# A change to a kernel

A Trainium2 kernel in raw Bass. Each change is traced through the code before it is run; then its result is given, and at the end why.

## The inputs

From the reference program:

~~~python
kernel_name = 'mk_perceiver_d1_seqx_r4_7b1e54'
~~~

The reference program's inputs, by name, type and shape:

~~~text
x: float32 [32, 32, 256]
ctx_1024: float32 [32, 257, 256]
mask_1x1xSxS2_ik1: int32 [1, 1, 32, 257]
L0_xattn_Wq: float32 [256, 256]
L0_xattn_bq: float32 [256]
L0_xattn_Wk: float32 [256, 256]
L0_xattn_bk: float32 [256]
L0_xattn_Wv: float32 [256, 256]
L0_xattn_bv: float32 [256]
L0_xattn_Wo: float32 [256, 256]
L0_xattn_bo: float32 [256]
L0_attn_W_Q: float32 [256, 256]
L0_attn_W_K: float32 [256, 256]
L0_attn_W_V: float32 [256, 256]
L0_attn_W_O: float32 [256, 256]
L0_ffn_router_w: float32 [256, 8]
L0_ffn_w0_kernel: float32 [8, 256, 1368]
L0_ffn_w1_kernel: float32 [8, 256, 1368]
L0_ffn_wo_kernel: float32 [8, 1368, 256]
~~~

## The kernel

This version passes the check below. Parts that the changes do not touch are left out, as marked.

~~~python
from contextlib import ExitStack
import concourse.bass as bass
from concourse import mybir
F32 = mybir.dt.float32
F32R = mybir.dt.float32r
I32 = mybir.dt.int32
ALU = mybir.AluOpType
ACT = mybir.ActivationFunctionType
X = mybir.AxisListType.X
P = 128
B, S, D = 32, 32, 256
SC = 257
NH, DH = 16, 16
KH = D // P
BT = P // S
TT = B // BT
HG = P // S
G = NH // HG
E, CAP = 8, 32
HF = 1368
HT = -(-HF // P)
SL = TT * CAP
WF = 3
SP_ = SL // P
EPS = 1e-5
RW, RH = 4, 3
EQ = 4
NT = EQ * HT
MASKED = -1e20
NC_ = 128 + 128 + 16 + 8 + 8 + 32 + 4 + 8 + 8 + 256
def constants():
    import numpy as np
    p = np.arange(P)
    ident = np.eye(P)
    before = (p[:, None] < p[None, :])
    freq = np.float32(10000.0) ** (np.float32(-2.0) * np.arange(DH // 2, dtype=np.float32) / np.float32(DH))
    angle = (p % S).astype(np.float32)[:, None] * freq
    cos, sin = np.cos(angle), np.sin(angle)
    causal = np.where(np.arange(S)[None, :] <= (p % S)[:, None], 0.0, -1e30)
    block = (p % 64)[:, None] // DH == np.arange(HG)
    expert = np.broadcast_to(np.arange(E) - E, (P, E))
    first_slot = np.broadcast_to(CAP * np.arange(E), (P, E))
    slot = np.broadcast_to(np.arange(E * CAP), (P, E * CAP))
    parts = [ident, before, np.repeat(cos, 2, 1), sin, -sin, causal, block, expert, first_slot, slot]
    table = np.concatenate([np.asarray(t, np.float32) for t in parts], 1)
    assert table.shape == (P, NC_)
    return table
def build(nc, x, ctx_in, mask, weights, xbq, xbk, xbv, xbo, router, w0, w1, wo, table, out):
    with ExitStack() as stack:
        program(nc, stack, x, ctx_in, mask, weights, xbq, xbk, xbv, xbo, router, w0, w1, wo, table, out)
def program(nc, stack, x, ctx_in, mask, weights, xbq, xbk, xbv, xbo, router, w0, w1, wo, table, out):
    def sb(name, shape, dt=F32, scope=stack):
        return scope.enter_context(nc.sbuf_tensor(name, shape, dt))
    def f(ap):
        return ap.bitcast(F32)
    tab = sb("tab", [P, NC_])
    at = [0]
    def column(n):
        at[0] += n
        return tab[:, at[0] - n:at[0]]
    ident, before = column(P), column(P)
    cos16, sin8, nsin8 = column(DH), column(DH // 2), column(DH // 2)
    causal, block, expert_no, first_slot, slot_no = column(S), column(HG), column(E), column(E), column(E * CAP)
    ones = sb("ones", [P, P])
    half = sb("half", [P, TT])
    WT_hi = sb("WT_hi", [P, 8, KH, D], F32R)
    WT_lo = sb("WT_lo", [P, 8, KH, D], F32R)
    x_sb = sb("x_sb", [P, TT, D])
    stat_all = sb("stat_all", [P, TT, NH, 2])
    crossed = ExitStack()
    O_all = sb("O_all", [P, TT, D], scope=crossed)
    VL_all = sb("VL_all", [P, TT, D], scope=crossed)
    crossed.close()
    y_hi, y_lo = sb("y_hi", [P, TT, D], F32R), sb("y_lo", [P, TT, D], F32R)
    bias_col = sb("bias_col", [P, 3 * KH])
    bq_col, bk_col, bv_col = (bias_col[:, KH * i:KH * i + KH] for i in range(3))
    bo_row = sb("bo_row", [P, D])
    router_sb = sb("router_sb", [P, KH, E])
    C_all = sb("C_all", [P, TT, E * CAP])
    XT_hi = sb("XT_hi", [P, KH, E, SL], F32R)
    XT_lo = sb("XT_lo", [P, KH, E, SL], F32R)
    early = ExitStack()
    mask_i = sb("mask_i", [P, SC], I32, early)
    mask_add = sb("mask_add", [P, SC], scope=early)
    QT = sb("QT", [P, KH, TT * P], scope=early)
    KLT = sb("KLT", [P, KH, B], scope=early)
    ctx_raw = sb("ctx_raw", [P, 4, KH, D], scope=early)
    prep = ExitStack()
    bias_raw = sb("bias_raw", [3 * KH, P], scope=prep)
    xn = sb("xn", [P, TT, D], scope=prep)
    bn = sb("bn", [P, TT, 6], scope=prep)
    mv = sb("mv", [P, TT, 2], scope=prep)
    rstd = sb("rstd", [P, TT], scope=prep)
    xnT_hi = sb("xnT_hi", [P, KH, TT * P], F32R, prep)
    xnT_lo = sb("xnT_lo", [P, KH, TT * P], F32R, prep)
    last_raw = sb("last_raw", [B, D], scope=prep)
    lastT_hi = sb("lastT_hi", [P, KH, B, S], F32R, prep)
    lastT_lo = sb("lastT_lo", [P, KH, B, S], F32R, prep)
    w_raw = sb("w_raw", [P, 8, KH, D], scope=prep)
    prep.close()
    ctxT_hi = sb("ctxT_hi", [P, 2, KH, 2 * P], F32R, early)
    ctxT_lo = sb("ctxT_lo", [P, 2, KH, 2 * P], F32R, early)
    KT = sb("KT", [P, 2, KH, SC + 1], scope=early)
    V = sb("V", [P, 4, 2, D], scope=early)
    Qb = sb("Qb", [P, 2, KH, HG, S], scope=early)
    Sc = sb("Sc", [P, 2, G, SC + 1], scope=early)
    Pr = sb("Pr", [P, 2, G, SC + 1], scope=early)
    nmax = sb("nmax", [P, 2, G], scope=early)
    PT = sb("PT", [P, 2, 2, G, P], scope=early)
# ... lines 110 to 144 left out
    CT = sb("CT", [P, TT, 2, P])
# ... lines 146 to 149 left out
    Y = sb("Y", [P, TT, 2, D])
    fin = sb("fin", [P, 4, D])
    bank = stack.enter_context(nc.psum_tensor("bank", [P, 8, 512], F32))
    bk = [bank[:, i, :] for i in range(8)]
    names = """const_in x_in bias_in bo_in last_in w_made w_hi w_lo router_in mask_in xbo_done
# ... lines 155 to 163 left out
        r_x_made r_x_kept diag_zero
        split_act split_dve split_pool h_made gelu_done h_done hhi_done hlo_done y_made
        y_read_act y_read_dve ct_made ct_read comb_made fin_done out_done hi2 turns_ve turns_po""".split()
    sm = {n: stack.enter_context(nc.semaphore(n)) for n in names}
    w_in = [stack.enter_context(nc.semaphore(f"w_in{i}")) for i in range(8)]
    ctx_in_sem = [stack.enter_context(nc.semaphore(f"ctx_in{i}")) for i in range(4)]
    CH = [(0, 4), (4, 8), (8, HT)]
    raw_in = [stack.enter_context(nc.semaphore(f"raw_in{i}")) for i in range(len(CH))]
    def width(t):
        return min(P, HF - t * P)
    def product3(pe, dst, a_hi, a_lo, b_hi, b_lo, first, last):
        pe.matmul(dst, a_hi, b_lo, start=first, stop=False)
        pe.matmul(dst, a_lo, b_hi, start=False, stop=False)
        return pe.matmul(dst, a_hi, b_hi, start=False, stop=last)
# ... lines 178 to 180 left out
    def free_slot(eng, n):
        if n >= 8:
            eng.wait_ge(sm["first_act"], n - 7)
            if any(by_dve[:n - 7]):
                eng.wait_ge(sm["first_dve"], sum(by_dve[:n - 7]))
    NS = len(slots)
    RAW_DMAS = [3, 3, 4]
    def split_ready(eng, e, t):
        for c, (t0, t1) in enumerate(CH):
            if t == t0:
                eng.wait_ge(raw_in[c], 16 * RAW_DMAS[c] * (e + 1))
    def exists(n, count):
        return not isinstance(n, int) or 0 <= n < count
    def beyond(n, least):
        return not isinstance(n, int) or n >= least
    def one(n):
        return slice(n, n + 1) if isinstance(n, int) else bass.ds(n, 1)
    def tile_of(array, t):
        return array[:, one(t), :].rearrange("p a n -> p (a n)")
    def halves(ap):
        return ap.rearrange("p (k n) -> p k n", k=KH)
    def front(t):
        return bk[1] if isinstance(t, int) and t == TT - 1 else bk[2]
    def back(t):
        return bk[5] if isinstance(t, int) and t == TT - 1 else bk[6]
    def values_of(t):
        return Vs[:, int(isinstance(t, int) and t == TT - 1)]
    BATCHES = [(0, TT - 2), (TT - 2, TT)]
    def late_weights(j, u):
        return {0: (3, 4), 1: (5, 6), 2: (7,)}.get(u, ()) if isinstance(j, int) and j == 0 else ()
    def pipeline(step):
        def run(eng):
            for j in range(3):
                step(j)
            with eng.Fori(3, TT - 1) as j:
                step(j)
            step(TT - 1)
        return run
    def wait_freed(eng, name, half_, n, ring):
        eng.wait_ge(sm[name], NT * half_ + max(n - ring + 1, 0) + 1)
    def done(half_, n):
        return NT * half_ + n + 2
    block_ = stack.enter_context(nc.Block())
    @block_.sync
    def _(sp):
        def load_weight(i):
            sp.dma_start(w_raw[:, i, :, :], weights[i].rearrange("(o p) n -> p o n", p=P)).then_inc(w_in[i], 16)
        sp.dma_start(tab[:, :], table).then_inc(sm["const_in"], 16)
        for i in range(WF):
            load_weight(i)
        sp.dma_start(last_raw[:, :], ctx_in[:, SC - 1, :]).then_inc(sm["last_in"], 16)
        for i, vec in enumerate((xbq, xbk, xbv)):
            sp.dma_start(bias_raw[KH * i:KH * i + KH, :], vec.rearrange("(k p) -> k p", p=P)).then_inc(sm["bias_in"], 16)
        sp.dma_start(x_sb[:, :, :], x.rearrange("(j b) s d -> (b s) j d", b=BT)).then_inc(sm["x_in"], 16)
        sp.dma_start(bo_row[:, :], xbo.rearrange("(a n) -> a n", a=1).broadcast_to([P, D])).then_inc(sm["bo_in"], 16)
        for h in range(HG):
            sp.dma_start(mask_i[h * S:(h + 1) * S, :], mask[0, 0]).then_inc(sm["mask_in"], 16)
        def load_ctx(j, first):
            for u in range(4):
                b = 4 * j + u
                if not first:
                    sp.wait_ge(sm["ctx_turned"], b - 3)
                src = ctx_in[bass.ds(b, 1), 0:2 * P, :] if not isinstance(b, int) else ctx_in[b:b + 1, 0:2 * P, :]
                sp.dma_start(ctx_raw[:, u, :, :], src.rearrange("a (t p) d -> p (a t) d", p=P)).then_inc(ctx_in_sem[u], 16)
        load_ctx(0, True)
        for i in range(WF, 8):
            load_weight(i)
        sp.dma_start(router_sb[:, :, :], router.rearrange("(k p) e -> p k e", p=P)).then_inc(sm["router_in"], 16)
        with sp.Fori(1, TT) as j:
            load_ctx(j, False)
        def load_expert(e, first):
            for c, (t0, t1) in enumerate(CH):
                if not first:
                    for s in ("split_act", "split_dve", "split_pool"):
                        sp.wait_ge(sm[s], HT * (e - 1) + t1 + 1)
                a, z = t0 * P, min(t1 * P, HF)
                for n, w in enumerate((w0, w1)):
                    src = w[bass.ds(e, 1), :, a:z] if not first else w[e:e + 1, :, a:z]
                    sp.dma_start(raw01[:, n, :, a:z], src.rearrange("a (k p) n -> p (a k) n", p=P)).then_inc(raw_in[c], 16)
                full = z // P * P
                src = wo[bass.ds(e, 1), a:full, :] if not first else wo[e:e + 1, a:full, :]
                sp.dma_start(raw2[:, t0:full // P, :], src.rearrange("a (t p) n -> p (a t) n", p=P)).then_inc(raw_in[c], 16)
                if full < z:
                    src = wo[bass.ds(e, 1), full:z, :] if not first else wo[e:e + 1, full:z, :]
                    sp.dma_start(raw2[0:z - full, HT - 1, :], src.rearrange("a p n -> p (a n)")).then_inc(raw_in[c], 16)
        sp.wait_ge(sm["o_read"], B)
        sp.wait_ge(sm["stats_moved"], B)
        load_expert(0, True)
        with sp.Fori(1, E) as e:
            load_expert(e, False)
        out_v = out.rearrange("(j b) s d -> (b s) j d", b=BT)
        for j in range(TT):
            sp.wait_ge(sm["fin_done"], j + 1)
            sp.dma_start(out_v[:, j, :], fin[:, j % 4, :]).then_inc(sm["out_done"], 16)
        sp.wait_ge(sm["out_done"], 16 * TT)
    @block_.tensor
    def _(pe):
        pe.wait_ge(sm["const_in"], 16)
        for n, (kind, i) in enumerate(slots):
            dst = bk[n % 8]
            free_slot(pe, n)
            if kind == "bias":
                pe.wait_ge(sm["bias_in"], 48)
                last = pe.transpose(dst[:, 0:3 * KH], bias_raw[:, :], ident[0:3 * KH, 0:3 * KH])
            elif kind == "w":
                pe.wait_ge(w_in[i], 16)
                for k in range(KH):
                    for o in range(KH):
                        last = pe.transpose(dst[:, k * D + o * P:k * D + (o + 1) * P],
                                            w_raw[:, i, o, k * P:(k + 1) * P], ident)
            elif kind == "xT":
                pe.wait_ge(sm["ln1_done"], 2 * i + 2)
                for k in range(KH):
                    for j in range(2):
                        last = pe.transpose(dst[:, k * D + j * P:k * D + (j + 1) * P],
                                            xn[:, 2 * i + j, k * P:(k + 1) * P], ident)
            elif kind == "q":
                t, n0 = i // 2, i % 2 * 512
                if i == 0:
                    pe.wait_ge(sm["first_act"], n)
                    pe.wait_ge(sm["first_dve"], sum(by_dve[:n]))
                for k in range(KH):
                    last = product3(pe, dst, WT_hi[:, 0, k, t * P:(t + 1) * P], WT_lo[:, 0, k, t * P:(t + 1) * P],
                                    xnT_hi[:, k, n0:n0 + 512], xnT_lo[:, k, n0:n0 + 512], k == 0, k == KH - 1)
            elif kind == "lastT":
                pe.wait_ge(sm["last_in"], 16)
                for k in range(KH):
                    last = pe.transpose(dst[:, k * B:(k + 1) * B], last_raw[:, k * P:(k + 1) * P], ident[0:B, 0:B])
            elif kind == "kl":
                pe.wait_ge(sm["first_act"], n)
                pe.wait_ge(sm["first_dve"], sum(by_dve[:n]))
                for t in range(KH):
                    for k in range(KH):
                        last = product3(pe, dst[:, t * B:(t + 1) * B], WT_hi[:, 1, k, t * P:(t + 1) * P],
                                        WT_lo[:, 1, k, t * P:(t + 1) * P], lastT_hi[:, k, :, 0], lastT_lo[:, k, :, 0],
# ... lines 316 to 409 left out
        def turn_weight(i):
            pe.wait_ge(w_in[i], 16)
            if i >= WF + 2:
                pe.wait_ge(sm["w_lo"], i - WF - 1)
            for k in range(KH):
                for o in range(KH):
                    last = pe.transpose(bk[(2, 6)[(i - WF) % 2]][:, k * D + o * P:k * D + (o + 1) * P],
                                        w_raw[:, i, o, k * P:(k + 1) * P], ident)
            last.then_inc(sm["w_made"], 1)
# ... lines 419 to 438 left out
        def turn_norm(t):
            if not exists(t, TT):
                return
            pe.wait_ge(sm["b_y"], t + 1)
            for k in range(KH):
                last = pe.transpose(front(t)[:, k * P:(k + 1) * P], y1[:, k * P:(k + 1) * P], ident)
            last.then_inc(sm["b_yT_made"], 1)
# ... lines 446 to 467 left out
        def scores(t, gp, gh):
            if not exists(t, TT):
                return
            if (gp, gh) == (0, 0):
                pe.wait_ge(sm["b_kT"], t + 1)
                pe.wait_ge(sm["b_qT"], t + 1)
            elif (gp, gh) == (1, 0):
                pe.wait_ge(sm["b_s0_made"], t + 1)
            for b in range(BT):
                at_ = ((gp * 2 + gh) * BT + b) * S
                last = pe.matmul(front(t)[:, at_:at_ + S], qTb[64 * gp:64 * gp + 64, gh, b, :, :],
                                 kT[64 * gp:64 * gp + 64, gh, b * S:(b + 1) * S], start=True, stop=True)
            if gh == 1:
                last.then_inc(sm[("b_s0_made", "b_s_made")[gp]], 1)
        def turn_self_probs(t):
            if not exists(t, TT):
                return
            pe.wait_ge(sm["b_exp"], t + 1)
            for g in range(G):
                last = pe.transpose(back(t)[:, g * P:(g + 1) * P], pr2[:, g % 2, g // 2, :, :], ident)
            last.then_inc(sm["b_pT_made"], 1)
        def self_outputs(t, g):
            if not exists(t, TT):
                return
            if g == 0:
                pe.wait_ge(sm["b_pT_act"], t + 1)
                pe.wait_ge(sm["b_pT_dve"], t + 1)
            for h in range(HG):
                c = (g * HG + h) * (DH + 1)
                last = pe.matmul(back(t)[:, c:c + DH + 1], PTd[:, g, h, :, :], values_of(t)[:, g * HG + h, :], start=True, stop=True)
            if g == G - 1:
                last.then_inc(sm["b_o_made"], 1)
        def turn_self(t):
            if not exists(t, TT):
                return
            pe.wait_ge(sm["b_o"], t + 1)
            for k in range(KH):
                last = pe.transpose(back(t)[:, k * P:(k + 1) * P], O2[:, k * P:(k + 1) * P], ident)
            last.then_inc(sm["b_oT_made"], 1)
# ... lines 507 to 515 left out
        def turn_router(t):
            if not exists(t, TT):
                return
            pe.wait_ge(sm["c_y"], t + 1)
            for k in range(KH):
                last = pe.transpose(back(t)[:, k * P:(k + 1) * P], y2[:, k * P:(k + 1) * P], ident)
            last.then_inc(sm["c_yT_made"], 1)
        def logits(t):
            if not exists(t, TT):
                return
            pe.wait_ge(sm["c_yT"], t + 1)
            for k in range(KH):
                last = pe.matmul(back(t)[:, 0:E], yTf[:, k, :], router_sb[:, k, :], start=k == 0, stop=k == KH - 1)
            last.then_inc(sm["c_logits_made"], 1)
# ... lines 530 to 539 left out
                    project_out(j - 3)
                elif u == 2:
                    turn_cross(j - 1)
                elif u == 3:
                    turn_norm(j - 1)
                turn_ctx(b + 2, (u + 2) % 4, 16 * (j + 1 + (u + 2) // 4))
                outputs(b - 2, (u - 2) % 4)
                if u == 0:
                    turn_qk(j - 2)
                elif u == 1:
                    scores(j - 2, 0, 1)
                elif u == 2:
                    turn_self_probs(j - 2)
                energies(b, u, 1)
                if u == 1:
                    logits(j - 3)
                elif u == 2:
                    project_cross(j - 1)
                elif u == 3:
                    project_self(j - 1, False)
                    turn_self(j - 2)
                keys(b + 1, (u + 1) % 4)
                if u == 0:
                    turn_router(j - 3)
                elif u == 1:
                    scores(j - 2, 1, 0)
                elif u == 2:
                    self_outputs(j - 2, 0)
                turn_probs(b - 1, (u - 1) % 4, 0)
                if u == 2:
                    self_outputs(j - 2, 1)
                turn_probs(b - 1, (u - 1) % 4, 1)
                if u == 1:
                    scores(j - 2, 1, 1)
                elif u == 2:
                    self_outputs(j - 2, 2)
                values(b + 1, (u + 1) % 4)
                if u == 0:
                    scores(j - 2, 0, 0)
                elif u == 2:
                    self_outputs(j - 2, 3)
                for i in late_weights(j, u):
                    turn_weight(i)
        pipeline(step)(pe)
        def positions(k):
            t0, t1 = BATCHES[k]
            n = (t1 - t0) * E
            pe.wait_ge(sm["r_chosen"], k + 1)
            pe.matmul(bk[0][:, 0:2 * n], before, chosen[:, :, t0:t1, :], start=True, stop=True)
            pe.matmul(bk[0][:, 2 * n:3 * n], ones[:, :], chosen[:, 0, t0:t1, :], start=True, stop=True)\
              .then_inc(sm["r_pos_made"], 1)
        def dispatch(t):
            pe.wait_ge(sm["c_kept"], t + 1)
            pe.wait_ge(sm["r_disp"], t + 1)
            if t >= 1:
                pe.wait_ge(sm["r_x_kept"], t)
            for i, src in enumerate((y_hi, y_lo)):
                for m in range(KH):
                    last = pe.matmul(bk[3 + i][:, m * D:(m + 1) * D], src[:, t, m * P:(m + 1) * P], disp[:, t % 2, :],
                                     start=True, stop=True)
            last.then_inc(sm["r_x_made"], 1)
        def turn_weights_of(i):
            if i >= 1:
                pe.wait_ge(sm["ct_read"], i)
            for q in range(4):
                t, k = 2 * i + q // 2, q % 2
                last = pe.transpose(bk[7][:, q * P:(q + 1) * P], C_all[:, t, k * P:(k + 1) * P], ident)
            last.then_inc(sm["ct_made"], 1)
        y_, z = TT - 2, TT - 1
        turn_probs(B - 1, (B - 1) % 4, 0)
        project_self(y_, True)
        project_out(y_ - 1)
        turn_probs(B - 1, (B - 1) % 4, 1)
        outputs(B - 2, (B - 2) % 4)
        turn_qk(y_)
        outputs(B - 1, (B - 1) % 4)
        turn_router(y_ - 1)
        scores(y_, 0, 0)
        scores(y_, 0, 1)
        turn_cross(z)
        scores(y_, 1, 0)
        project_cross(z)
        scores(y_, 1, 1)
        logits(y_ - 1)
        turn_norm(z)
        project_self(z, False)
        turn_self_probs(y_)
        project_self(z, True)
        turn_qk(z)
        self_outputs(y_, 0)
        self_outputs(y_, 1)
        scores(z, 0, 0)
        scores(z, 0, 1)
        scores(z, 1, 0)
        positions(0)
        scores(z, 1, 1)
        self_outputs(y_, 2)
        self_outputs(y_, 3)
        turn_self(y_)
        dispatch(0)
        turn_self_probs(z)
        project_out(y_)
        dispatch(1)
        for g in range(G):
            self_outputs(z, g)
        turn_router(y_)
        turn_self(z)
        logits(y_)
        dispatch(2)
        project_out(z)
        dispatch(3)
        turn_router(z)
        logits(z)
        dispatch(4)
        turn_weights_of(0)
        turn_weights_of(1)
        dispatch(5)
        turn_weights_of(2)
        positions(1)
        dispatch(y_)
        dispatch(z)
        turn_weights_of(3)
        pe.wait_ge(sm["r_x_kept"], TT)
        pe.wait_ge(sm["ct_read"], 4)
        def up(half_, n):
            if n >= NT:
                return
            e, t = EQ * half_ + n // HT, n % HT
            w = width(t)
            pe.wait_ge(sm["split_act"], done(half_, n))
            pe.wait_ge(sm["split_dve"], done(half_, n))
            wait_freed(pe, "h_done", half_, n, RH)
            for i in range(2):
                for k in range(KH):
                    last = product3(pe, bk[3 * i + n % RH][0:w, 0:SL], W01_hi[:, n % RW, i, k, 0:w],
                                    W01_lo[:, n % RW, i, k, 0:w], XT_hi[:, k, one(e), :], XT_lo[:, k, one(e), :],
                                    k == 0, k == KH - 1)
            last.then_inc(sm["h_made"], 1)
        def down(half_, n):
            q, t = n // HT, n % HT
            w = width(t)
            pe.wait_ge(sm["hhi_done"], done(half_, n))
            pe.wait_ge(sm["hlo_done"], done(half_, n))
            pe.wait_ge(sm["split_pool"], done(half_, n))
            if t == 0:
                for by in ("y_read_act", "y_read_dve"):
                    pe.wait_ge(sm[by], EQ * half_ + max(q - 1, 0) + 1)
            for h in range(SP_):
                last = product3(pe, bk[6 + q % 2][:, h * D:(h + 1) * D], hid_hi[0:w, n % RW, h * P:(h + 1) * P],
                                hid_lo[0:w, n % RW, h * P:(h + 1) * P], W2_hi[0:w, n % RW, :], W2_lo[0:w, n % RW, :],
                                t == 0 and h == 0, t == HT - 1 and h == SP_ - 1)
            last.then_inc(sm["y_made"], 1)
        pe.sem_inc(sm["h_made"], 1)
        pe.sem_inc(sm["y_made"], 1)
        with pe.Fori(0, E // EQ) as half_:
            up(half_, 0)
            up(half_, 1)
            for n in range(NT):
                up(half_, n + 2)
                down(half_, n)
        pe.wait_ge(sm["y_read_dve"], E + 1)
        pe.wait_ge(sm["y_read_act"], E + 1)
        for t in range(TT):
            for k in range(2):
                last = pe.matmul(bk[t][:, 0:D], CT[:, t, k, :], Y[:, t, k, :], start=k == 0, stop=k == 1)
            last.then_inc(sm["comb_made"], 1)
    @block_.scalar
    def _(ac):
        for n, (kind, i) in enumerate(slots):
            src = bk[n % 8]
            ac.wait_ge(sm["first_made"], n + 1)
            if kind == "bias":
                last = ac.activation(bias_col[:, :], src[:, 0:3 * KH], ACT.Copy)
            elif kind == "w":
                last = ac.activation(WT_hi[:, i, :, :], src.rearrange("p (k n) -> p k n", k=KH), ACT.Copy)
            elif kind == "xT":
                last = ac.activation(xnT_hi[:, :, i * D:(i + 1) * D], src.rearrange("p (k n) -> p k n", k=KH), ACT.Copy)
            elif kind == "q":
                t, n0 = i // 2, i % 2 * 512
                last = ac.activation(QT[:, t, n0:n0 + 512], src, ACT.Identity, bias=bq_col[:, t:t + 1])
            elif kind == "lastT":
                last = ac.activation(lastT_hi[:, :, :, :].rearrange("p k b s -> p (k b) s"),
                                     src[:, 0:KH * B].unsqueeze(2).broadcast_to([P, KH * B, S]), ACT.Copy)
            elif kind == "kl":
                for t in range(KH):
                    last = ac.activation(KLT[:, t, :], src[:, t * B:(t + 1) * B], ACT.Identity, bias=bk_col[:, t:t + 1])
            elif kind == "vl":
                last = ac.activation(VL_all[:, 2 * i:2 * i + 2, :], src.rearrange("p (k n) -> p k n", k=2), ACT.Copy)
            last.then_inc(sm["first_act"], 1)
        def split_weight(i):
            ac.wait_ge(sm["w_made"], i - WF + 1)
            ac.activation(WT_hi[:, i, :, :], halves(bk[(2, 6)[(i - WF) % 2]]), ACT.Copy).then_inc(sm["w_hi"], 1)
        def split_ctx(b, r):
            if not exists(b, B):
                return
            ac.wait_ge(sm["ctx_turned"], b + 1)
            if beyond(b, 2):
                ac.wait_ge(sm["v_made"], b - 1)
            ac.activation(ctxT_hi[:, r % 2, :, :], halves(bk[0]), ACT.Copy).then_inc(sm["ctx_hi"], 1)
# ... lines 739 to 788 left out
        def keep_self_values(t):
            keep(t, "b_v_made", values_of(t)[:, :, 0:DH], front(t)[:, 0:D].rearrange("p (h d) -> p h d", d=DH), "b_v")
        def split_norm(t):
            keep(t, "b_yT_made", yT_hi[:, :, :], halves(front(t)[:, 0:D]), "b_yT_hi")
        def keep_self_keys(t):
            keep(t, "b_qkT_made", kT[:, :, :], halves(front(t)[:, D:2 * D]), "b_kT")
        def split_self(t):
            keep(t, "b_oT_made", O2T_hi[:, :, :], halves(back(t)[:, 0:D]), "b_oT_hi")
        def keep_router(t):
            keep(t, "c_yT_made", yTf[:, :, :], halves(back(t)[:, 0:D]), "c_yT")
        def keep_logits(t):
            if exists(t, TT):
                keep(t, "c_logits_made", tile_of(lg, t), back(t)[:, 0:E], "c_lg")
# ... lines 802 to 852 left out
        pipeline(step)(ac)
        def split(half_, n):
            if n >= NT:
                return
            e, t = EQ * half_ + n // HT, n % HT
            w = width(t)
            split_ready(ac, e, t)
            wait_freed(ac, "h_made", half_, n, RW)
            ac.activation(W01_hi[:, n % RW, :, :, 0:w].rearrange("p i k n -> p (i k) n"),
                          raw01[:, :, :, t * P:t * P + w].rearrange("p i k n -> p (i k) n"), ACT.Copy)\
              .then_inc(sm["split_act"], 1)
        def keep_expert(half_, q):
            ac.wait_ge(sm["y_made"], done(half_, HT * q + HT - 1))
            for g in range(2):
                dst = Y[q * CAP:(q + 1) * CAP, g::4, one(half_), :].rearrange("p h a n -> p (h a) n")
                last = ac.activation(dst, halves(bk[6 + q % 2][g * CAP:(g + 1) * CAP, :]), ACT.Copy)
            last.then_inc(sm["y_read_act"], 1)
        ac.sem_inc(sm["split_act"], 1)
        ac.sem_inc(sm["gelu_done"], 1)
        ac.sem_inc(sm["hhi_done"], 1)
        ac.sem_inc(sm["y_read_act"], 1)
        def router_exp(k):
            t0, t1 = BATCHES[k]
            ac.wait_ge(sm["r_shifted"], k + 1)
            ac.activation(eq_[:, t0:t1, :], rest[:, t0:t1, :], ACT.Exp).then_inc(sm["r_exp"], 1)
        def keep_inputs(t):
            ac.wait_ge(sm["r_x_made"], t + 1)
            for i, dst in enumerate((XT_hi, XT_lo)):
                last = ac.activation(dst[:, :, :, t * CAP:(t + 1) * CAP],
                                     bk[3 + i].rearrange("p (k e c) -> p k e c", k=KH, e=E), ACT.Copy)
            last.then_inc(sm["r_x_kept"], 1)
        def keep_weights_of(i):
            ac.wait_ge(sm["ct_made"], i + 1)
            ac.activation(CT[:, 2 * i:2 * i + 2, :, :], bk[7].rearrange("p (t k n) -> p t k n", t=2, k=2), ACT.Copy)\
              .then_inc(sm["ct_read"], 1)
        y_, z = TT - 2, TT - 1
        keep_probs(B - 1, (B - 1) % 4)
        keep_self_values(y_)
        keep_self_keys(y_)
        keep_router(y_ - 1)
        split_cross(z)
        keep_logits(y_ - 1)
        split_norm(z)
        self_exp(y_)
        router_exp(0)
        spread_probs(y_)
        keep_self_values(z)
        keep_self_keys(z)
        self_exp(z)
        split_self(y_)
        keep_inputs(0)
        spread_probs(z)
        keep_inputs(1)
        keep_router(y_)
        split_self(z)
        keep_logits(y_)
        keep_inputs(2)
        keep_inputs(3)
        keep_router(z)
        keep_logits(z)
        keep_inputs(4)
        keep_weights_of(0)
        keep_weights_of(1)
        router_exp(1)
        keep_inputs(5)
        keep_weights_of(2)
        keep_inputs(y_)
        keep_inputs(z)
        keep_weights_of(3)
        with ac.Fori(0, E // EQ) as half_:
            for n in range(3):
                split(half_, n)
            for n in range(NT):
                w = width(n % HT)
                ac.wait_ge(sm["h_made"], done(half_, n))
                wait_freed(ac, "h_done", half_, n, RH)
                ac.activation(act[0:w, n % RH, :], bk[n % RH][0:w, 0:SL], ACT.Gelu_apprx_tanh).then_inc(sm["gelu_done"], 1)
                split(half_, n + 3)
                ac.wait_ge(sm["h_done"], done(half_, n))
                wait_freed(ac, "y_made", half_, n, RW)
                ac.activation(hid_hi[0:w, n % RW, :], hid[0:w, n % RH, :], ACT.Copy).then_inc(sm["hhi_done"], 1)
                if n % HT == 2 and n > HT:
                    keep_expert(half_, n // HT - 1)
            keep_expert(half_, EQ - 1)
    @block_.vector
    def _(ve):
        ve.memset(ones[:, :], 1.0)
        ve.memset(half[:, :], -0.5).then_inc(sm["ones_set"], 1)
        def low(n, kind, i):
            ve.wait_ge(sm["first_act"], n + 1)
            src = bk[n % 8]
            if kind == "w":
                hi, lo = WT_hi[:, i, :, :], WT_lo[:, i, :, :]
            elif kind == "xT":
                hi, lo = xnT_hi[:, :, i * D:(i + 1) * D], xnT_lo[:, :, i * D:(i + 1) * D]
            if kind == "lastT":
                hi, lo = (z[:, :, :, :].rearrange("p k b s -> p (k b) s") for z in (lastT_hi, lastT_lo))
                src = src[:, 0:KH * B].unsqueeze(2).broadcast_to([P, KH * B, S])
            else:
                src = halves(src)
            ve.tensor_tensor(lo, src, f(hi), ALU.subtract).then_inc(sm["first_dve"], 1)
        for n, (kind, i) in enumerate(slots):
            if kind in ("w", "lastT"):
                low(n, kind, i)
        ve.wait_ge(sm["x_in"], 16)
        for j in range(TT):
            ve.bn_stats(bn[:, j, :], x_sb[:, j, :]).then_inc(sm["ln1_stats"], 1)
        ve.wait_ge(sm["ln1_stats"], TT)
        for j in range(TT):
            ve.bn_aggr(mv[:, j, :], bn[:, j, :]).then_inc(sm["ln1_stats"], 1)
        ve.wait_ge(sm["ln1_stats"], 2 * TT)
        ve.tensor_scalar(mv[:, :, 1], mv[:, :, 1], EPS, None, ALU.add).then_inc(sm["ln1_var"], 1)
        ve.wait_ge(sm["ln1_rstd"], 1)
        for j in range(TT):
            ve.tensor_scalar(xn[:, j, :], x_sb[:, j, :], mv[:, j, 0:1], rstd[:, j:j + 1], ALU.subtract, ALU.mult)\
              .then_inc(sm["ln1_done"], 1)
        for n, (kind, i) in enumerate(slots):
            if kind == "xT":
                low(n, kind, i)
        ve.wait_ge(sm["mask_in"], 64)
        ve.tensor_scalar(mask_add[:, :], mask_i[:, :], 0.0, MASKED * 4.0, ALU.is_equal, ALU.mult).then_inc(sm["maskb_set"], 1)
        def split_weight(i):
            ve.wait_ge(sm["w_hi"], i - WF + 1)
            ve.tensor_tensor(WT_lo[:, i, :, :], halves(bk[(2, 6)[(i - WF) % 2]]), f(WT_hi[:, i, :, :]), ALU.subtract)\
              .then_inc(sm["w_lo"], 1)
        def split_ctx(b, r):
            if not exists(b, B):
                return
            ve.wait_ge(sm["ctx_hi"], b + 1)
            if beyond(b, 2):
                ve.wait_ge(sm["v_made"], b - 1)
            ve.tensor_tensor(ctxT_lo[:, r % 2, :, :], halves(bk[0]), f(ctxT_hi[:, r % 2, :, :]), ALU.subtract)\
              .then_inc(sm["ctx_lo"], 1)
        def maxima(b, r, pair):
# ... lines 987 to 989 left out
            for q in range(2):
                g = 2 * pair + q
                if beyond(b, 2):
                    ve.wait_ge(sm["p_ready"], 4 * b - 7 + g)
                ve.sem_inc(sm["turns_ve"], 1)
                ve.tensor_tensor_reduce(Sc[:, r % 2, g, 0:SC], bk[3 + q][:, 0:SC], mask_add[:, :], -0.25, 3e38,
                                        ALU.add, ALU.min, nmax[:, r % 2, g:g + 1]).then_inc(sm["s_read"], 1)
        def rows_of(array, b, r):
            t = b // BT if isinstance(b, int) else (b - r) // BT
            return array[r * S:(r + 1) * S, one(t)]
# ... lines 1000 to 1008 left out
        def move_stats(b, r):
            ve.wait_ge(sm["p_ready"], 4 * b + 4)
            rows = rows_of(stat_all, b, r).rearrange("p a h k -> p (a h) k").rearrange("p (g h) k -> p g h k", h=HG)
            for h in range(HG):
                last = ve.tensor_copy(rows[:, :, h, :], Pr[h * S:(h + 1) * S, r % 2, :, SC - 1:SC + 1])
            last.then_inc(sm["stats_moved"], 1)
# ... lines 1015 to 1024 left out
        def invert_sums(t):
# ... lines 1026 to 1028 left out
            if beyond(t, 1):
                ve.wait_ge(sm["a_norm"], t)
            ve.sem_inc(sm["turns_ve"], 1)
            ve.reciprocal(rinv[:, :], stat_all[:, one(t), :, 1].rearrange("p a h -> p (a h)")).then_inc(sm["a_inv"], 1)
        def split_cross(t):
# ... lines 1034 to 1040 left out
        def add_and_norm(t, who, part):
# ... lines 1042 to 1055 left out
            if beyond(t, 1):
                ve.wait_ge(sm[who + "_y"], t)
            ve.sem_inc(sm["turns_ve"], 1)
            ve.bn_stats(ln_bn[who][:, :], tile_of(x_sb, t)).then_inc(sm[who + "_bn"], 1)
            ve.wait_ge(sm[who + "_bn"], t + 1)
            ve.sem_inc(sm["turns_ve"], 1)
            ve.bn_aggr(ln_mv[who][:, :], ln_bn[who][:, :]).then_inc(sm[who + "_mv"], 1)
            ve.wait_ge(sm[who + "_mv"], t + 1)
            ve.tensor_scalar(ln_mv[who][:, 1:2], ln_mv[who][:, 1:2], EPS, None, ALU.add).then_inc(sm[who + "_var"], 1)
        def low_parts(t, hi_done, lo, src, hi, ready):
            if not exists(t, TT):
                return
            ve.wait_ge(sm[hi_done], t + 1)
            ve.tensor_tensor(lo, src, f(hi), ALU.subtract).then_inc(sm[ready], 1)
        def split_norm(t):
            low_parts(t, "b_yT_hi", yT_lo[:, :, :], halves(front(t)[:, 0:D]), yT_hi[:, :, :], "b_yT_lo")
        def split_self(t):
            low_parts(t, "b_oT_hi", O2T_lo[:, :, :], halves(back(t)[:, 0:D]), O2T_hi[:, :, :], "b_oT_lo")
# ... lines 1074 to 1086 left out
        def spread_queries(t):
            if not exists(t, TT):
                return
            ve.wait_ge(sm["b_kT"], t + 1)
            if beyond(t, 1):
                ve.wait_ge(sm["b_s_made"], t)
            ve.tensor_tensor(qTb[:, :, :, :, :].rearrange("p k b h s -> p (k b) h s"),
                             front(t)[:, 0:D].rearrange("p (kb s) -> p kb s", s=S).unsqueeze(2).broadcast_to([P, KH * BT, HG, S]),
                             block.unsqueeze(1).unsqueeze(3).broadcast_to([P, KH * BT, HG, S]), ALU.mult)\
              .then_inc(sm["b_qT"], 1)
        flat = lambda t: t[:, :, :, :, :].rearrange("p a g b s -> p (a g b) s")
        def shift_scores(t):
            if not exists(t, TT):
                return
            ve.wait_ge(sm["b_s_made"], t + 1)
            if beyond(t, 1):
                ve.wait_ge(sm["b_exp"], t)
            ve.scalar_tensor_tensor(out=flat(sc2), in0=front(t).rearrange("p (q s) -> p q s", s=S), scalar=0.25,
                                    in1=causal.unsqueeze(1).broadcast_to([P, NH, S]), op0=ALU.mult, op1=ALU.add)\
              .then_inc(sm["b_scaled"], 1)
            ve.wait_ge(sm["b_scaled"], t + 1)
            ve.tensor_reduce(mx2[:, :], flat(sc2), X, ALU.max).then_inc(sm["b_max"], 1)
            ve.wait_ge(sm["b_max"], t + 1)
            ve.tensor_tensor(flat(sc2), flat(sc2), mx2[:, :].unsqueeze(2).broadcast_to([P, NH, S]), ALU.subtract)\
              .then_inc(sm["b_shift"], 1)
        def normalise(t):
            if not exists(t, TT):
                return
            ve.wait_ge(sm["b_o_made"], t + 1)
            sums = back(t)[:, 0:NH * (DH + 1)].rearrange("p (h d) -> p h d", d=DH + 1)
            ve.reciprocal(inv2[:, :], sums[:, :, DH]).then_inc(sm["b_inv"], 1)
            ve.wait_ge(sm["b_inv"], t + 1)
            ve.tensor_tensor(O2[:, :].rearrange("p (h d) -> p h d", d=DH), sums[:, :, 0:DH],
                             inv2[:, :].unsqueeze(2).broadcast_to([P, NH, DH]), ALU.mult).then_inc(sm["b_o"], 1)
# ... lines 1121 to 1134 left out
        def step(j):
            for u in range(4):
# ... lines 1137 to 1161 left out
                if u == 1:
                    shift_scores(j - 2)
                elif u == 2:
                    add_and_norm(j - 1, "b", 1)
# ... lines 1166 to 1170 left out
        def chain(ins):
            ins.then_inc(sm["r_dve"], 1)
            count[0] += 1
            ve.wait_ge(sm["r_dve"], count[0])
        def batch(k):
            t = slice(*BATCHES[k])
            n = t.stop - t.start
            return t, n, (lambda a: a[:, t].unsqueeze(2).broadcast_to([P, n, E])), \
                (lambda a: a.unsqueeze(1).broadcast_to([P, n, E]))
        def shift_logits(k):
            t, n, per_expert, _ = batch(k)
            ve.wait_ge(sm["c_lg"], t.stop)
            chain(ve.tensor_reduce(rmax[:, t], lg[:, t, :], X, ALU.max))
            ve.tensor_tensor(rest[:, t, :], lg[:, t, :], per_expert(rmax), ALU.subtract).then_inc(sm["r_shifted"], 1)
        def gates_of(k):
            t, n, per_expert, _ = batch(k)
            ve.wait_ge(sm["r_exp"], k + 1)
            chain(ve.tensor_reduce(rsum[:, t], eq_[:, t, :], X, ALU.add))
            chain(ve.reciprocal(rinv_[:, t], rsum[:, t]))
            chain(ve.tensor_tensor(gates[:, t, :], eq_[:, t, :], per_expert(rinv_), ALU.mult))
        def choose(k, c):
            t, n, per_expert, per_tile = batch(k)
            src = (gates, rest)[c]
            chain(ve.tensor_reduce(gate[:, c, t], src[:, t, :], X, ALU.max))
            chain(ve.tensor_tensor(eq_[:, t, :], src[:, t, :], per_expert(gate[:, c, :]), ALU.is_equal))
            chain(ve.tensor_tensor(pick[:, t, :], eq_[:, t, :], per_tile(expert_no), ALU.mult))
            chain(ve.tensor_reduce(lowest[:, t], pick[:, t, :], X, ALU.min))
            chain(ve.tensor_tensor(chosen[:, c, t, :], per_tile(expert_no), per_expert(lowest), ALU.is_equal))
            if c == 0:
                chain(ve.tensor_tensor(weighted[:, t, :], chosen[:, 0, t, :], gates[:, t, :], ALU.mult))
                chain(ve.tensor_tensor(rest[:, t, :], gates[:, t, :], weighted[:, t, :], ALU.subtract))
            else:
                ve.sem_inc(sm["r_chosen"], 1)
        def slots_of(k):
            t, n, _, _ = batch(k)
            ve.wait_ge(sm["r_pos_made"], k + 1)
            bank_pos = bk[0][:, 0:3 * n * E].rearrange("p (w t e) -> p w t e", w=3, t=n)
            chain(ve.tensor_scalar(counted[:, t, :], bank_pos[:, 2], float(CAP), None, ALU.min))
            ve.tensor_copy(pos[:, 0, t, :], bank_pos[:, 0])
            chain(ve.tensor_tensor(pos[:, 1, t, :], bank_pos[:, 1], counted[:, t, :], ALU.add))
            chain(ve.tensor_scalar(over[:, :, t, :], pos[:, :, t, :], float(CAP), 1e4, ALU.is_ge, ALU.mult))
            chain(ve.tensor_tensor(over[:, :, t, :], over[:, :, t, :], pos[:, :, t, :], ALU.add))
            chain(ve.tensor_tensor(over[:, :, t, :], over[:, :, t, :],
                                   first_slot.unsqueeze(1).unsqueeze(1).broadcast_to([P, 2, n, E]), ALU.add))
            chain(ve.tensor_tensor(over[:, :, t, :], over[:, :, t, :], chosen[:, :, t, :], ALU.mult))
            chain(ve.tensor_reduce(slot_of[:, :, t], over[:, :, t, :], X, ALU.add))
        def weigh(t):
            ve.tensor_scalar(C_all[:, t, :], slot_no, slot_of[:, 0, t:t + 1], gate[:, 0, t:t + 1], ALU.is_equal, ALU.mult)
            if t >= 2:
                ve.wait_ge(sm["r_both"], t - 1)
            ve.tensor_scalar(second[:, t % 2, :], slot_no, slot_of[:, 1, t:t + 1], gate[:, 1, t:t + 1],
                             ALU.is_equal, ALU.mult).then_inc(sm["r_first"], 1)
        def tokens_of(t):
            ve.wait_ge(sm["r_both"], t + 1)
            if t >= 2:
                ve.wait_ge(sm["r_x_made"], t - 1)
            ve.tensor_scalar(disp[:, t % 2, :], C_all[:, t, :], 0.0, None, ALU.not_equal).then_inc(sm["r_disp"], 1)
        y_, z = TT - 2, TT - 1
        keep_probs(B - 1, (B - 1) % 4, 0)
        add_and_norm(y_ - 1, "c", 0)
        keep_probs(B - 1, (B - 1) % 4, 1)
        keep_outputs(B - 2, (B - 2) % 4)
        add_and_norm(y_ - 1, "c", 1)
        invert_sums(z)
        spread_queries(y_)
        keep_outputs(B - 1, (B - 1) % 4)
        split_cross(z)
        add_and_norm(z, "b", 0)
        add_and_norm(z, "b", 1)
        split_norm(z)
        shift_scores(y_)
        rotate(z)
        shift_logits(0)
        spread_probs(y_)
        gates_of(0)
        choose(0, 0)
        spread_queries(z)
        choose(0, 1)
        slots_of(0)
        weigh(0)
        weigh(1)
        shift_scores(z)
        tokens_of(0)
        normalise(y_)
        split_self(y_)
        tokens_of(1)
        spread_probs(z)
        weigh(2)
        add_and_norm(y_, "c", 0)
        add_and_norm(y_, "c", 1)
        tokens_of(2)
        weigh(3)
        tokens_of(3)
        weigh(4)
        normalise(z)
        split_self(z)
        add_and_norm(z, "c", 0)
        tokens_of(4)
        add_and_norm(z, "c", 1)
        weigh(5)
        tokens_of(5)
        shift_logits(1)
        gates_of(1)
        choose(1, 0)
        choose(1, 1)
        slots_of(1)
        weigh(y_)
        weigh(z)
        tokens_of(y_)
        tokens_of(z)
        def split(half_, n):
            if n >= NT:
                return
            e, t = EQ * half_ + n // HT, n % HT
            w = width(t)
            split_ready(ve, e, t)
            ve.wait_ge(sm["split_act"], done(half_, n))
            wait_freed(ve, "h_made", half_, n, RW)
            ve.tensor_tensor(W01_lo[:, n % RW, :, :, 0:w].rearrange("p i k n -> p (i k) n"),
                             raw01[:, :, :, t * P:t * P + w].rearrange("p i k n -> p (i k) n"),
                             f(W01_hi[:, n % RW, :, :, 0:w]).rearrange("p i k n -> p (i k) n"), ALU.subtract)\
              .then_inc(sm["split_dve"], 1)
        def keep_expert(half_, q):
            ve.wait_ge(sm["y_made"], done(half_, HT * q + HT - 1))
            for g in range(2, 4):
                dst = Y[q * CAP:(q + 1) * CAP, g::4, one(half_), :].rearrange("p h a n -> p (h a) n")
                last = ve.tensor_copy(dst, halves(bk[6 + q % 2][g * CAP:(g + 1) * CAP, :]))
            last.then_inc(sm["y_read_dve"], 1)
        ve.sem_inc(sm["split_dve"], 1)
        ve.sem_inc(sm["h_done"], 1)
        ve.sem_inc(sm["hlo_done"], 1)
        ve.sem_inc(sm["y_read_dve"], 1)
        with ve.Fori(0, E // EQ) as half_:
            for n in range(3):
                split(half_, n)
            for n in range(NT):
                w = width(n % HT)
                ve.wait_ge(sm["gelu_done"], done(half_, n))
                wait_freed(ve, "hhi_done", half_, n, RH)
                wait_freed(ve, "hlo_done", half_, n, RH)
                ve.tensor_tensor(hid[0:w, n % RH, :], bk[3 + n % RH][0:w, 0:SL], act[0:w, n % RH, :], ALU.mult)\
                  .then_inc(sm["h_done"], 1)
                split(half_, n + 3)
                ve.wait_ge(sm["hhi_done"], done(half_, n))
                wait_freed(ve, "y_made", half_, n, RW)
                ve.tensor_tensor(hid_lo[0:w, n % RW, :], hid[0:w, n % RH, :], f(hid_hi[0:w, n % RW, :]), ALU.subtract)\
                  .then_inc(sm["hlo_done"], 1)
                if n % HT == 2 and n > HT:
                    keep_expert(half_, n // HT - 1)
            keep_expert(half_, EQ - 1)
        for j in range(TT):
            ve.wait_ge(sm["comb_made"], j + 1)
            if j >= 4:
                ve.wait_ge(sm["out_done"], 16 * 4)
            ve.tensor_tensor(fin[:, j % 4, :], bk[j][:, 0:D], x_sb[:, j, :], ALU.add).then_inc(sm["fin_done"], 1)
    @block_.gpsimd
    def _(po):
        po.wait_ge(sm["ones_set"], 1)
        po.wait_ge(sm["ln1_var"], 1)
        po.tensor_tensor(rstd[:, :], mv[:, :, 1], half[:, :], ALU.pow).then_inc(sm["ln1_rstd"], 1)
        po.wait_ge(sm["const_in"], 16)
        po.wait_ge(sm["bo_in"], 16)
        po.wait_ge(sm["ln1_done"], TT)
        for j in range(TT):
            po.tensor_tensor(x_sb[:, j, :], x_sb[:, j, :], bo_row[:, :], ALU.add).then_inc(sm["xbo_done"], 1)
        po.wait_ge(sm["first_act"], NS)
        po.wait_ge(sm["first_dve"], sum(by_dve))
        def spread(b, r):
            if not exists(b, B):
                return
            if beyond(b, 2):
                po.wait_ge(sm["s_made"], 2 * b - 2)
            for_b = slice(b * S, (b + 1) * S) if isinstance(b, int) else bass.ds(b * S, S)
            po.tensor_tensor(Qb[:, r % 2, :, :, :], QT[:, :, for_b].unsqueeze(2).broadcast_to([P, KH, HG, S]),
                             block.unsqueeze(1).unsqueeze(3).broadcast_to([P, KH, HG, S]), ALU.mult)\
              .then_inc(sm["qb_ready"], 1)
            po.tensor_copy(KT[:, r % 2, :, 2 * P:SC], KLT[:, :, one(b)]).then_inc(sm["kl_ready"], 1)
        def by_head(ap):
            return ap.rearrange("p (h d) -> p h d", d=DH)
        def finish_cross(t):
            if not exists(t, TT):
                return
            if beyond(t, 1):
                po.wait_ge(sm["a_oT_made"], t)
            po.wait_ge(sm["a_inv"], t + 1)
            prob = stat_all[:, one(t), :, 0].rearrange("p a h -> p (a h)")
            po.tensor_tensor(by_head(Ot[:, :]), by_head(tile_of(VL_all, t)), prob.unsqueeze(2).broadcast_to([P, NH, DH]),
                             ALU.mult).then_inc(sm["a_last"], 1)
            po.wait_ge(sm["o_read"], BT * t + BT)
            po.wait_ge(sm["a_last"], t + 1)
            po.tensor_tensor(Ot[:, :], Ot[:, :], tile_of(O_all, t), ALU.add).then_inc(sm["a_add"], 1)
            po.wait_ge(sm["a_add"], t + 1)
            po.tensor_tensor(by_head(Ot[:, :]), by_head(Ot[:, :]), rinv[:, :].unsqueeze(2).broadcast_to([P, NH, DH]),
                             ALU.mult).then_inc(sm["a_norm"], 1)
        def rotate(t):
            if not exists(t, TT):
                return
            po.wait_ge(sm["b_cos"], t + 1)
            po.wait_ge(sm["b_sin"], t + 1)
            po.tensor_tensor(qk[:, :], qk[:, :], qk_s[:, :, :].rearrange("p h d -> p (h d)"), ALU.add).then_inc(sm["b_rope"], 1)
        def power(t, who):
            if not exists(t, TT):
                return
            po.wait_ge(sm[who + "_var"], t + 1)
            po.tensor_tensor(ln_r[who][:, :], ln_mv[who][:, 1:2], half[:, 0:1], ALU.pow).then_inc(sm[who + "_r"], 1)
        def keep_normed(t):
            if not exists(t, TT):
                return
            po.wait_ge(sm["c_y"], t + 1)
            po.sem_inc(sm["turns_po"], 1)
            po.tensor_copy(tile_of(y_hi, t), y2[:, :]).then_inc(sm["c_rounded"], 1)
            po.wait_ge(sm["c_rounded"], t + 1)
# ... lines 1383 to 1402 left out
        def add_choices(t):
            po.wait_ge(sm["r_first"], t + 1)
            po.tensor_tensor(C_all[:, t, :], C_all[:, t, :], second[:, t % 2, :], ALU.add).then_inc(sm["r_both"], 1)
# ... lines 1406 to 1423 left out
        po.wait_ge(sm["r_x_kept"], TT)
        po.sem_inc(sm["split_pool"], 1)
        with po.Fori(0, E // EQ) as half_:
            for n in range(NT):
                e, t = EQ * half_ + n // HT, n % HT
                w = width(t)
                split_ready(po, e, t)
                wait_freed(po, "y_made", half_, n, RW)
                po.sem_inc(sm["turns_po"], 1)
                po.tensor_copy(W2_hi[0:w, n % RW, :], raw2[0:w, t, :]).then_inc(sm["hi2"], 1)
                po.wait_ge(sm["hi2"], NT * half_ + n + 1)
                po.tensor_tensor(W2_lo[0:w, n % RW, :], raw2[0:w, t, :], f(W2_hi[0:w, n % RW, :]), ALU.subtract)\
                  .then_inc(sm["split_pool"], 1)
_SQUARE = ["L0_xattn_Wq", "L0_xattn_Wk", "L0_xattn_Wv", "L0_xattn_Wo", "L0_attn_W_Q", "L0_attn_W_K", "L0_attn_W_V",
           "L0_attn_W_O"]
_INS = ["x", "ctx_1024", "mask_1x1xSxS2_ik1", *_SQUARE, "L0_xattn_bq", "L0_xattn_bk", "L0_xattn_bv", "L0_xattn_bo",
        "L0_ffn_router_w", "L0_ffn_w0_kernel", "L0_ffn_w1_kernel", "L0_ffn_wo_kernel"]
def make(nc, arrays):
    ap = {n: nc.dram_tensor(f"in_{n}", a.shape, mybir.dt.from_np(a.dtype), kind="ExternalInput").ap()
          for n, a in arrays.items()}
    out = nc.dram_tensor("out", (B, S, D), F32, kind="ExternalOutput").ap()
    build(nc, ap["x"], ap["ctx_1024"], ap["mask_1x1xSxS2_ik1"], [ap[n] for n in _SQUARE], ap["L0_xattn_bq"],
          ap["L0_xattn_bk"], ap["L0_xattn_bv"], ap["L0_xattn_bo"], ap["L0_ffn_router_w"], ap["L0_ffn_w0_kernel"],
          ap["L0_ffn_w1_kernel"], ap["L0_ffn_wo_kernel"], ap["table"], out)
# ... lines 1448 to 1458 left out
~~~

## The check

Each version is built for the chip and then run in the instruction-level simulator with its race detector on. The run must end, and the outputs must be finite and agree with the reference within bounds. A version can fail by a data race, a semaphore race, a deadlock, NaN or inf, wrong values, a read of memory that it has not written, or a refusal by the build. The simulator fills memory that was never written with NaN and refuses most reads of bytes that still belong to an earlier tile. The race detector takes semaphore waits and drains, with what follows from them, as order. Queue order serves between TensorE's matmuls and transposes, except in the row-tile case below; on another engine it does not order a compute instruction's write after an earlier compute instruction's read, whatever the distance. It also counts as data races, when nothing orders them, two engines on one PSUM bank and 32-partition quadrant, reads included; two matmuls from different row tiles of one tiling mode into one bank and quadrant; and two Pool instructions in which different Q7 cores both read or both write the same 16 partitions, the cores being counted from each operand's start partition. A wait on an engine's compute instruction covers its earlier compute instructions. Most reads of SBUF or PSUM bytes last written under another tensor's name are refused, padding included.

## Change 1, to the kernel above

~~~diff
--- before.py
+++ after.py
@@ -62,6 +62,7 @@
     cos16, sin8, nsin8 = column(DH), column(DH // 2), column(DH // 2)
     causal, block, expert_no, first_slot, slot_no = column(S), column(HG), column(E), column(E), column(E * CAP)
     ones = sb("ones", [P, P])
+    gelu_first = sb("gelu_first", [P, 1])
     half = sb("half", [P, TT])
     WT_hi = sb("WT_hi", [P, 8, KH, D], F32R)
     WT_lo = sb("WT_lo", [P, 8, KH, D], F32R)
@@ -581,6 +582,7 @@
                 for i in late_weights(j, u):
                     turn_weight(i)
         pipeline(step)(pe)
+        pe.sem_inc(sm["h_made"], 1)
         def positions(k):
             t0, t1 = BATCHES[k]
             n = (t1 - t0) * E
@@ -629,9 +631,9 @@
         self_outputs(y_, 0)
         self_outputs(y_, 1)
         scores(z, 0, 0)
+        positions(0)
         scores(z, 0, 1)
         scores(z, 1, 0)
-        positions(0)
         scores(z, 1, 1)
         self_outputs(y_, 2)
         self_outputs(y_, 3)
@@ -689,7 +691,6 @@
                                 hid_lo[0:w, n % RW, h * P:(h + 1) * P], W2_hi[0:w, n % RW, :], W2_lo[0:w, n % RW, :],
                                 t == 0 and h == 0, t == HT - 1 and h == SP_ - 1)
             last.then_inc(sm["y_made"], 1)
-        pe.sem_inc(sm["h_made"], 1)
         pe.sem_inc(sm["y_made"], 1)
         with pe.Fori(0, E // EQ) as half_:
             up(half_, 0)
@@ -914,14 +915,15 @@
         keep_weights_of(0)
         keep_weights_of(1)
         router_exp(1)
+        ac.activation(gelu_first[:, :], half[:, 0:1], ACT.Gelu_apprx_tanh)
+        for n in range(3):
+            split(0, n)
         keep_inputs(5)
         keep_weights_of(2)
         keep_inputs(y_)
         keep_inputs(z)
         keep_weights_of(3)
         with ac.Fori(0, E // EQ) as half_:
-            for n in range(3):
-                split(half_, n)
             for n in range(NT):
                 w = width(n % HT)
                 ac.wait_ge(sm["h_made"], done(half_, n))
@@ -933,6 +935,9 @@
                 ac.activation(hid_hi[0:w, n % RW, :], hid[0:w, n % RH, :], ACT.Copy).then_inc(sm["hhi_done"], 1)
                 if n % HT == 2 and n > HT:
                     keep_expert(half_, n // HT - 1)
+            with ac.Fori(half_, E // EQ - 1):
+                for n in range(3):
+                    split(half_ + 1, n)
             keep_expert(half_, EQ - 1)
     @block_.vector
     def _(ve):
@@ -1247,9 +1252,9 @@
         spread_queries(z)
         choose(0, 1)
         slots_of(0)
+        shift_scores(z)
         weigh(0)
         weigh(1)
-        shift_scores(z)
         tokens_of(0)
         normalise(y_)
         split_self(y_)
@@ -1300,9 +1305,9 @@
         ve.sem_inc(sm["h_done"], 1)
         ve.sem_inc(sm["hlo_done"], 1)
         ve.sem_inc(sm["y_read_dve"], 1)
+        for n in range(3):
+            split(0, n)
         with ve.Fori(0, E // EQ) as half_:
-            for n in range(3):
-                split(half_, n)
             for n in range(NT):
                 w = width(n % HT)
                 ve.wait_ge(sm["gelu_done"], done(half_, n))
@@ -1317,6 +1322,9 @@
                   .then_inc(sm["hlo_done"], 1)
                 if n % HT == 2 and n > HT:
                     keep_expert(half_, n // HT - 1)
+            with ve.Fori(half_, E // EQ - 1):
+                for n in range(3):
+                    split(half_ + 1, n)
             keep_expert(half_, EQ - 1)
         for j in range(TT):
             ve.wait_ge(sm["comb_made"], j + 1)
~~~

### Trace

1. The hunks, in the diff's order.
- `gelu_first`: a new [P, 1] F32 tensor in SBUF, 4 data bytes per partition.
- PE: `pe.sem_inc(sm["h_made"], 1)` moves from before the expert loop to just after `pipeline(step)(pe)`.
- PE: `positions(0)` (bank 0) moves ahead of `scores(z, 0, 1)` and `scores(z, 1, 0)` (bank 1).
- ACT: a Gelu into `gelu_first` and `split(0, 0..2)` are issued after `router_exp(1)`; the loop's opening splits go. A nested `ac.Fori(half_, E // EQ - 1)` runs `split(half_ + 1, 0..2)` before the last `keep_expert`.
- DVE: `shift_scores(z)` moves ahead of `weigh(0)` and `weigh(1)`. The split hoisting matches ACT's.

2. `gelu_first`. Its only access is one ACT write, and no instruction reads it. The input is `half[:, 0:1]`, written by `ve.memset(half[:, :], -0.5)`. ACT never waits on `ones_set`. Is the read ordered? `router_exp(1)` on the same queue first waits `r_shifted` >= 2, incremented by DVE long after the memset, and a wait covers that engine's earlier instructions. The read is ordered and finite. Operands are fp32 in SBUF, legal for ScalarE.

3. Table contents. The Trainium skill says that a Copy is filler in every activation set, so the Copy activations between this Gelu and the loop stay valid. The last printed Exp is `router_exp(1)`, in front of the new Gelu.

4. `h_made` values. The first increment is still the single `sem_inc`; later ones come from `up`, on the same PE queue. `split(0, n)` for n = 0, 1, 2 waits 0 + max(n-3, 0) + 1 = 1. Only the `sem_inc` can supply 1, as no `up` is issued before it. `up(0, 0)` takes it to 2, and the first Gelu in ACT's expert loop waits `done(0, 0)` = 2. The counts are unchanged.

5. What did the late `sem_inc` protect? It stood after `pe.wait_ge(sm["r_x_kept"], TT)` and `ct_read` >= 4. That ordered the first W01 writes after all dispatch work. Those waits no longer precede the first splits. W01 has no earlier contents of its own; the question is whether its bytes alias a tensor still in use. Its allocation is in left-out lines, so this cannot be closed by address. What still precedes ACT's write includes `r_shifted` >= 2, hence DVE through `tokens_of(5)` and `shift_logits(1)`, and ACT's own `keep_logits(z)`, hence PE through `logits(z)`. Cross and self attention are therefore finished on PE, ACT and DVE. Still live are router arrays, `disp`, `C_all`, `y_hi/lo`, `XT`, `CT`. `C_all`, `XT` and `y_hi/lo` are printed as allocated in the main stack and `CT` is a late tensor, so the visible ones do not share. Pool's reads in `keep_normed` for later tiles are not shown to be ordered; the remainder rests on unseen lines.

6. Source of the early splits. `split_ready(ac, 0, 0)` waits `raw_in[0]` >= 48: three DMAs of 16, as `RAW_DMAS[0]` = 3. SP issues them after `o_read` >= 32 and `stats_moved` >= 32, both from finished cross attention. Tiles 1 and 2 lie in chunk (0, 4), so one wait serves. Nothing in chunk 0 of expert 0 depends on `keep_inputs(5)`, so ACT is not blocked in a cycle. `ac.sem_inc(sm["split_act"], 1)` comes earlier on the queue, so the splits raise it to 2, 3, 4, equal to `done(0, n)`.

7. DVE's `split(0, n)` is issued after its initial `sem_inc`s and waits `split_act` 2, 3, 4 before reading W01_hi. Its queue position is effectively the old one.

8. `positions(0)`. It waits `r_chosen` >= 1, from `choose(0, 1)`, which DVE issues after `spread_queries(z)`. Does `choose` need PE's scores of z? Its chain needs `r_exp`, from `router_exp(0)`, issued behind `self_exp(y_)`; DVE's `shift_scores(y_)` is already issued. No cycle. The two calls passed over contain no cross-engine wait except PE's own `b_s0_made`, so bank 0 loses no ordering.

9. Row tiles: the scores with gp = 0 and gp = 1 use partitions 0-63 and 64-127 into bank 1. The skill warns that such matmuls need synchronization. `pe.wait_ge(sm["b_s0_made"], t + 1)` still stands between them; `positions` writes bank 0, never bank 1.

10. `shift_scores(z)` earlier. It waits `b_s_made` >= 8, and PE reaches `scores(z, 1, 1)` once `r_chosen` is 1. `slots_of(0)` waits `r_pos_made` 1 before it, and PE gives that earlier now. Could Pool sit in `add_choices(0)`, waiting `r_first`, while z's scores need Pool's rotation? `spread_queries(z)` already waits `b_kT` >= 8 before any `weigh` in both orders, so no new cycle. `b_exp` >= 7 comes from `self_exp(y_)`. `self_outputs` and `turn_self(y_)` follow on PE, and `turn_self(y_)` waits on later DVE work only.

11. End of the first half. HT = 11, NT = 44. The loop's last split is n = 43. The nested loop for `half_` = 0 covers 0 up to 1, one trip: `split(1, 0..2)`. Slots: 44 % 4 = 0, so 0, 1, 2 follow slot 3. `wait_freed` gives 44 + 0 + 1 = 45, meaning all 44 `up` calls of half 0 are complete, so slots 0 to 2 (last read by n = 40, 41, 42) are free. `split_act` becomes 46, 47, 48 = `done(1, n)`. For `half_` = 1 the range is 1 to 1, no trip; the builder must accept a register start and an empty range, and the Trainium skill does not say. No printed line contradicts it.

12. Cycle check there. `raw_in[0]` >= 16 * 3 * 5 = 240 needs SP's expert 4, chunk 0, after the splits reach 33 + 4 + 1 = 38. Pool's n = 36 needs `y_made` >= 34, that is `down(0, 32)`. PE reaches it, as q = 3 needs only `y_read` >= 3, from the reads of experts 0 and 1. Delayed `keep_expert(0, 3)` is required first by `down(1, 1*0)` at q = 1 or 0.

13. Correction of the last clause: `down(1, 0)` waits 4 + 0 + 1 = 5, which is `keep_expert(0, 3)`. ACT and DVE issue it after the splits, which do not need `down(1, 0)`. `up(1, 0)` waits `h_done` 45, so banks 0 and 3 are read out. No cycle.

14. Weighing. No certain fault appears. The riskiest access is the early W01_hi write, ordered by `ac.wait_ge(sm["r_shifted"], k + 1)` and `keep_logits(z)`; residual doubt is the unseen allocation and the empty nested loop. The version is expected to pass.

Verdict before the run: it passes the check (chance of passing: 75 in 100).

### Result

The version deadlocked.

~~~text
DeadlockException: Deadlock detected!
simulate(): machine quiescent with 5 timeline(s) still parked — deadlock:
  The program has branches, so an instruction said to be still to come may never run.
  Core 0: DVE is stuck at I-7875 (FusedRegOps, just before kernel.py:1294): raw_in0 (Sem236) is 384 and must be >= 432. Everything found on this core that adds to it has run; SP I-153 (DMACopy, kernel.py:263) is the last in program order.
  Core 0: ACT is stuck at I-7814 (FusedRegOps, just before kernel.py:862): raw_in0 (Sem236) is 384 and must be >= 432. Everything found on this core that adds to it has run; SP I-153 (DMACopy, kernel.py:263) is the last in program order.
  Core 0: PL is stuck at I-7764 (EventSemaphore): barrier_Pool_Activation_PE_DVE_SP_gather (Sem96) is 0 and must be >= 4. SP I-7761 (Drain, just after kernel.py:275) would add 1, but comes 9 instructions after I-194, where SP is stuck; 3 more instructions would add to it.
  Core 0: SP is stuck at I-194 (DMACopy, kernel.py:275): fin_done (Sem219) is 0 and must be >= 1. DVE I-7074 (TensorTensor, kernel.py:1333) would add 1, but comes 17 instructions after I-7875, where DVE is stuck; 7 more instructions would add to it.
  Core 0: PE is stuck at I-3603 (EventSemaphore, just before kernel.py:705): y_read_dve (Sem215) is 8 and must be >= 9. DVE I-6618 (TensorCopy, kernel.py:1302) adds 1 on each pass of its loop, and DVE is stuck in that loop at I-7875; 3 more instructions would add to it.
~~~

## Trying a fix

ACT and DVE are both parked on `raw_in0` at 384, needing 432. `RAW_DMAS[0]` is 3, so eight experts give 8 * 48 = 384, while 432 = 48 * 9 is asked only by `split_ready` for e = 8. That is `split(half_ + 1, 0)` with `half_` = 1: the added `Fori(half_, E // EQ - 1)` ran its body although its range was 1 to 1, against step 11's "no trip". Both engines stop before the last `keep_expert`; PE sees `y_read_dve` 8 of 9, and SP lacks `fin_done`. The repair must keep expert 4's early splits in half 0 and emit none in half 1. Two halves known at build time allow a Python loop and a Python `if` on both engines, with no runtime branch. The other printed `Fori` ranges are constant and not empty.

~~~diff
--- before.py
+++ after.py
@@ -924,5 +924,5 @@
         keep_inputs(z)
         keep_weights_of(3)
-        with ac.Fori(0, E // EQ) as half_:
+        for half_ in range(E // EQ):
             for n in range(NT):
                 w = width(n % HT)
@@ -936,5 +936,5 @@
                 if n % HT == 2 and n > HT:
                     keep_expert(half_, n // HT - 1)
-            with ac.Fori(half_, E // EQ - 1):
+            if half_ + 1 < E // EQ:
                 for n in range(3):
                     split(half_ + 1, n)
@@ -1308,5 +1308,5 @@
         for n in range(3):
             split(0, n)
-        with ve.Fori(0, E // EQ) as half_:
+        for half_ in range(E // EQ):
             for n in range(NT):
                 w = width(n % HT)
@@ -1323,5 +1323,5 @@
                 if n % HT == 2 and n > HT:
                     keep_expert(half_, n // HT - 1)
-            with ve.Fori(half_, E // EQ - 1):
+            if half_ + 1 < E // EQ:
                 for n in range(3):
                     split(half_ + 1, n)
~~~

With integer halves the splits cover experts 0 to 7 once, so `raw_in0` is never asked above 384 and the last `keep_expert` runs. Counts stay equal to PE's looped ones, and `one` and `split_ready` accept integers. The new risk is a longer instruction stream on ACT and DVE. A hidden fault could remain in the unseen allocation behind the early W01 writes or in the final combine; the run that reached the second half's end makes a further deadlock unlikely. Chance of passing: 84 in 100.

The patched version passed the check.

The run confirms that ACT and DVE pass the last half and the combine ends within bounds; it was not run on a chip. The fault is cured without added waits: expert 4's early splits stay in half 0, and half 1 emits none. Given up are the runtime loops over the halves on ACT and DVE, whose bodies are now emitted twice. No run tested either engine's hunks alone.

## Why change 1 failed

The rule that decides the case comes from the deadlock run: a nested `Fori` whose start is the outer loop's register ran its body although start and end were both 1, so such a loop does not serve as a guard.

Before the change, the three opening splits stood at the head of each outer trip with `half_` itself, so e never passed 7 and every load that they waited for existed.

A chip executing the same emitted branches would likely hang too, since the Trainium skill (Debugging Trainium Hangs) names unsatisfiable semaphore waits as a cause. The chip case is not run.

The trace in hindsight. Step 11 met the place and closed it wrongly: after "no trip" it added "No printed line contradicts it". Zero trips was assumed without a source, and the absence of a contradiction served as the proof.

The body's wait should have been evaluated for the trip that the range was meant to exclude, and set against what `load_expert` supplies. No other printed `Fori` vouched for an empty range. Step 14 repeated the open point as mere residual doubt. The patched version decides it when the kernel is built.

Step 12 has a smaller slip. `down(0, 32)` has q = 32 // 11 = 2, not 3, and with t = 10 it has no `y_read` wait of its own; the wait of that q stands in `down(0, 22)` and is for 2, not 3. The conclusion there survives. Its last clause was already corrected by step 13.

To carry over. When a loop with a register start is used as a guard, work out the body's waits for the trip where the range is empty. If that trip would do harm, here by demanding more than the semaphore can ever receive, zero trips must be established rather than assumed.
